# Query parts staged in full-width buffers and stacked by DMA with the keys; projection and value-bias staging buffers folded into existing memory

A Trainium2 kernel in raw Bass, reviewed for correctness before it was run.

## The reference

~~~python
import numpy as np
import jax
import jax.numpy as jnp
def _softmax(x, axis=-1):
    return jax.nn.softmax(x, axis=axis)
def _gelu(x):
    return jax.nn.gelu(x, approximate=True)
def _silu(x):
    return jax.nn.silu(x)
def _sigmoid(x):
    return jax.nn.sigmoid(x)
def _layernorm(x, axis=-1, eps=1e-05):
    m = jnp.mean(x, axis=axis, keepdims=True)
    v = jnp.var(x, axis=axis, keepdims=True)
    return (x - m) / jnp.sqrt(v + eps)
def _scatter_add(tgt, idx, src, axis=0):
    return tgt.at[idx].add(src)
def _segment_sum(src, seg, n):
    return jax.ops.segment_sum(src, seg, n)
kernel_name = 'mk_prb_d1_jaxref_r8_894094'
def setup_inputs(seed: int=0):
    np.random.seed(seed)
    _w = jnp.asarray
    def _L0_attn_setup():
        import jax, jax.numpy as jnp
        import numpy as np
        B, S, E, H, Dh = (2, 256, 128, 16, 64)
        key = jax.random.key(seed)
        ks = jax.random.split(key, 8)
        w = 0.02
        return {'x': jax.random.normal(ks[0], (B, S, E), jnp.float32), 'Wq': jax.random.normal(ks[1], (H, Dh, E), jnp.float32) * w, 'bq': jax.random.normal(ks[2], (H, Dh), jnp.float32) * w, 'Wk': jax.random.normal(ks[3], (H, Dh, E), jnp.float32) * w, 'bk': jax.random.normal(ks[4], (H, Dh), jnp.float32) * w, 'Wv': jax.random.normal(ks[5], (H, Dh, E), jnp.float32) * w, 'bv': jax.random.normal(ks[6], (H, Dh), jnp.float32) * w, 'proj': jax.random.normal(ks[7], (H * Dh, E), jnp.float32) * w}
    _L0_attn_in = _L0_attn_setup()
    def _L0_ffn_setup():
        import jax, jax.numpy as jnp
        import numpy as np
        B, C, D, O = (4, 512, 128, 128)
        PROJ = 32
        RANKS = [1, 2, 4, 8]
        E = len(RANKS)
        CLAMP_MAX = float(np.log(1.0 / 0.01))
        def _l2norm(v, axis):
            return v / jnp.maximum(jnp.linalg.norm(v, axis=axis, keepdims=True), 1e-12)
        key = jax.random.key(seed)
        ks = jax.random.split(key, 16)
        inp = {'x': jax.random.normal(ks[0], (B, C, D), dtype=jnp.float32), 'W': jax.random.normal(ks[1], (O, D), dtype=jnp.float32) / np.sqrt(D), 'Wp': jax.random.normal(ks[2], (PROJ, D), dtype=jnp.float32) / np.sqrt(D), 'bp': jnp.zeros((PROJ,), dtype=jnp.float32), 'sim': jax.random.normal(ks[3], (PROJ, E), dtype=jnp.float32) * 0.01, 'temp': jnp.full((1,), np.log(1.0 / 0.5), dtype=jnp.float32)}
        for i, r in enumerate(RANKS):
            inp[f'Wd{i}'] = jax.random.normal(ks[4 + 2 * i], (r, D), dtype=jnp.float32) / r
            inp[f'Wu{i}'] = jax.random.normal(ks[5 + 2 * i], (O, r), dtype=jnp.float32) * 0.01
        return inp
    _L0_ffn_in = _L0_ffn_setup()
    _d = {'L0_attn_x': _L0_attn_in['x'], 'L0_attn_Wq': _L0_attn_in['Wq'], 'L0_attn_bq': _L0_attn_in['bq'], 'L0_attn_Wk': _L0_attn_in['Wk'], 'L0_attn_bk': _L0_attn_in['bk'], 'L0_attn_Wv': _L0_attn_in['Wv'], 'L0_attn_bv': _L0_attn_in['bv'], 'L0_attn_proj': _L0_attn_in['proj'], 'L0_ffn_W': _L0_ffn_in['W'], 'L0_ffn_Wp': _L0_ffn_in['Wp'], 'L0_ffn_bp': _L0_ffn_in['bp'], 'L0_ffn_sim': _L0_ffn_in['sim'], 'L0_ffn_temp': _L0_ffn_in['temp'], 'L0_ffn_Wd0': _L0_ffn_in['Wd0'], 'L0_ffn_Wu0': _L0_ffn_in['Wu0'], 'L0_ffn_Wd1': _L0_ffn_in['Wd1'], 'L0_ffn_Wu1': _L0_ffn_in['Wu1'], 'L0_ffn_Wd2': _L0_ffn_in['Wd2'], 'L0_ffn_Wu2': _L0_ffn_in['Wu2'], 'L0_ffn_Wd3': _L0_ffn_in['Wd3'], 'L0_ffn_Wu3': _L0_ffn_in['Wu3']}
    _x0 = _d['L0_attn_x']
    _d['L0_attn_x'] = jax.random.normal(jax.random.fold_in(jax.random.key(seed), 1), (16, 512, 128), dtype=_x0.dtype)
    del _x0
    return _d
def reference(L0_attn_x, L0_attn_Wq, L0_attn_bq, L0_attn_Wk, L0_attn_bk, L0_attn_Wv, L0_attn_bv, L0_attn_proj, L0_ffn_W, L0_ffn_Wp, L0_ffn_bp, L0_ffn_sim, L0_ffn_temp, L0_ffn_Wd0, L0_ffn_Wu0, L0_ffn_Wd1, L0_ffn_Wu1, L0_ffn_Wd2, L0_ffn_Wu2, L0_ffn_Wd3, L0_ffn_Wu3):
    def _L0_attn_ref(x, Wq, bq, Wk, bk, Wv, bv, proj):
        import jax, jax.numpy as jnp
        import numpy as np
        B, S, E, H, Dh = (2, 256, 128, 16, 64)
        b, s, e = x.shape
        h, dh, _ = Wq.shape
        scale = jnp.sqrt(jnp.asarray(dh, x.dtype))
        q = jnp.einsum('bse,hde->bhsd', x, Wq) + bq[None, :, None, :]
        k = jnp.einsum('bse,hde->bhsd', x, Wk) + bk[None, :, None, :]
        v = jnp.einsum('bse,hde->bhsd', x, Wv) + bv[None, :, None, :]
        causal = jnp.triu(jnp.ones((s, s), bool), 1)
        scores = jnp.einsum('bhsd,bhtd->bhst', q, k) / scale
        scores = jnp.where(causal[None, None], -jnp.inf, scores)
        att = jax.nn.softmax(scores, axis=-1) / scale
        z = jnp.einsum('bhst,bhtd->bhsd', att, v)
        z = z.reshape(b, s, h * dh)
        return z @ proj
    def _L0_ffn_ref(x, W, Wp, bp, sim, temp, Wd0, Wu0, Wd1, Wu1, Wd2, Wu2, Wd3, Wu3):
        import jax, jax.numpy as jnp
        import numpy as np
        B, C, D, O = (4, 512, 128, 128)
        PROJ = 32
        RANKS = [1, 2, 4, 8]
        E = len(RANKS)
        CLAMP_MAX = float(np.log(1.0 / 0.01))
        def _l2norm(v, axis):
            return v / jnp.maximum(jnp.linalg.norm(v, axis=axis, keepdims=True), 1e-12)
        base = jnp.einsum('bcd,od->bco', x, W)
        xf = x.reshape(-1, x.shape[-1])
        proj = _l2norm(xf @ Wp.T + bp, axis=1)
        simn = _l2norm(sim, axis=0)
        scale = jnp.exp(jnp.minimum(temp, CLAMP_MAX))
        logits = proj @ simn * scale
        lw = jax.nn.softmax(logits, axis=1)
        top1 = jnp.argmax(lw, axis=1)
        ret = jnp.where(jnp.arange(E)[None, :] == top1[:, None], lw, 0.0)
        ret = ret.reshape(x.shape[0], x.shape[1], E)
        downs = (Wd0, Wd1, Wd2, Wd3)
        ups = (Wu0, Wu1, Wu2, Wu3)
        l = jnp.stack([jnp.einsum('bcr,or->bco', jnp.einsum('bcd,rd->bcr', x, d), u) for d, u in zip(downs, ups)], axis=2)
        res = jnp.sum(ret[..., None] * l, axis=2)
        return base + res
    x = L0_attn_x
    xn = _layernorm(x, axis=-1)
    x = x + _L0_attn_ref(xn, L0_attn_Wq, L0_attn_bq, L0_attn_Wk, L0_attn_bk, L0_attn_Wv, L0_attn_bv, L0_attn_proj) + _L0_ffn_ref(xn, L0_ffn_W, L0_ffn_Wp, L0_ffn_bp, L0_ffn_sim, L0_ffn_temp, L0_ffn_Wd0, L0_ffn_Wu0, L0_ffn_Wd1, L0_ffn_Wu1, L0_ffn_Wd2, L0_ffn_Wu2, L0_ffn_Wd3, L0_ffn_Wu3)
    return x
_drawn_inputs = setup_inputs
def setup_inputs(seed=0):
    import zlib
    import numpy as np
    out = dict(_drawn_inputs(seed))
    spreads = {'L0_ffn_bp': (0.0, 0.8)}
    factors = {'L0_attn_Wq': 8.0,
     'L0_attn_bq': 8.0,
     'L0_attn_Wk': 8.0,
     'L0_attn_bk': 8.0,
     'L0_attn_Wv': 8.0,
     'L0_attn_bv': 8.0,
     'L0_attn_proj': 8.0,
     'L0_ffn_Wp': 3.079,
     'L0_ffn_sim': 2.981,
     'L0_ffn_Wd0': 3.469,
     'L0_ffn_Wu0': 3.253,
     'L0_ffn_Wd1': 5.642,
     'L0_ffn_Wu1': 5.608,
     'L0_ffn_Wd2': 7.971,
     'L0_ffn_Wu2': 7.913,
     'L0_ffn_Wd3': 8.0,
     'L0_ffn_Wu3': 8.0}
    for name, (base, spread) in spreads.items():
        noise = np.random.default_rng([zlib.crc32(name.encode()), seed]).standard_normal(out[name].shape)
        drawn = base * np.exp(spread * noise) if base else spread * noise
        out[name] = jnp.asarray(drawn.astype(out[name].dtype))
    for name, factor in factors.items():
        out[name] = (out[name] * factor).astype(out[name].dtype)
    return out
~~~

## The kernel before

This version passed the check below.

Parts that the change does not touch are left out, as marked.

~~~python
from contextlib import ExitStack
import concourse.bass as bass
from concourse import mybir
F32 = mybir.dt.float32
F32R = mybir.dt.float32r
ALU = mybir.AluOpType
ACT = mybir.ActivationFunctionType
AX_X = mybir.AxisListType.X
P = 128
NBATCH, S, E = 16, 512, 128
H, DH = 16, 64
NPAIR = H // 2
NBLK = S // P
RANKS = (1, 2, 4, 8)
NEXP = len(RANKS)
RSUM = sum(RANKS)
PROJ = 32
NRD = PROJ + RSUM
RPAD = 48
PARTS, PART = 3, 32
LN_EPS = 1e-5
CLAMP_MAX = 4.605170185988092
L2_EPS = 1e-12
INV_SCALE = 1.0 / DH ** 0.5
MASKED = -1e30
HUGE = 3e38
UNITS = NPAIR * NBLK
OCT = 8
NOCT = H // OCT
OCT_PAIRS = OCT // 2
OCT_STEPS = OCT_PAIRS * NBLK
ROWS = S // H
LAG_T = 3
LAG_PV = (8, 10)
LAG_Z = (9, 11)
LAG_OUT = ((27, 31, 35, 39), (25, 27, 31, 35))
NROT = 4
JOBS = {}
LEAD = {"k": NBLK, "q": NBLK + 1}
# ... lines 40 to 45 left out
V_STEPS = (29, 30, 1, 5, 9, 13, 17, 21)
for _n, _s in enumerate(V_STEPS):
    JOBS[_s] = ("v", _n)
AHEAD = (25, 27, 28, 29, 30, 31)
KEY_STEPS = sorted(_s for _s in JOBS if JOBS[_s][0] == "k")
HI_KINDS = ("q", "k", "xt")
STEP_ROUTER, STEP_GATED = 6, 26
STEP_EVAC, STEP_BASE, STEP_OUT, STEP_FINAL, STEP_LORA = 20, 23, 22, 23, 29
STEPS_STATS, STEP_AGGR, STEP_VAR = (15, 19), 20, 21
STEP_PRODUCTS, STEP_UNORM, STEP_EXPERTS = 8, 12, 17
R_CHAIN = 20
R_FIRST = 23
def bank_of(s):
    return s % 2
def count_jobs(s, kinds=None):
    jobs = [j for j in JOBS if bank_of(j) == bank_of(s) and (kinds is None or JOBS[j][0] in kinds)]
    return len([j for j in jobs if j in AHEAD]) + len([j for j in jobs if j <= s]), len(jobs)
class Counts:
# ... lines 64 to 81 left out
    def oct(self, o):
        return self.at(NOCT, o + 1)
    def job(self, s, back=0):
        n, per_batch = count_jobs(s)
        return self.at(per_batch, n - back * per_batch)
    def hi(self, s, back=0):
        n, per_batch = count_jobs(s, HI_KINDS)
        return self.at(per_batch, n - back * per_batch)
# ... lines 90 to 92 left out
def wait(eng, semaphore, value):
    if not isinstance(value, int) or value > 0:
        eng.wait_ge(semaphore, value)
def own(h):
    return slice(DH * h, DH * h + DH)
def other(h):
    return own(1 - h)
def width(s):
    return P * (s % NBLK + 1)
def build(nc, x, Wq, bq, Wk, bk, Wv, bv, proj, W, Wp, bp, sim, temp, Wd, Wu, out):
    with ExitStack() as ctx:
        def sb(name, shape, dt=F32):
            return ctx.enter_context(nc.sbuf_tensor(name, shape, dt))
        def psum(name):
            return ctx.enter_context(nc.psum_tensor(name, [P, S], F32))
        def sem(name):
            return ctx.enter_context(nc.semaphore(name))
        scores = [psum(f"scores{h}") for h in range(2)]
        ptp = [psum(f"ptp{h}") for h in range(2)]
        zp = psum("zp")
        outp = psum("outp")
        jobp = [psum(f"jobp{n}") for n in range(2)]
        weight_banks = [*scores, *ptp, zp, outp]
        w_hi = [sb(f"w_hi{n}", [P, H * DH], F32R) for n in range(3)]
        w_lo = [sb(f"w_lo{n}", [P, H * DH], F32R) for n in range(3)]
        projs = sb("projs", [P, NPAIR, E])
        proj_hi = sb("proj_hi", [P, NPAIR, E], F32R)
        proj_lo = sb("proj_lo", [P, NPAIR, E], F32R)
        small_in = sb("small_in", [P, 3, P])
        bqk_in = sb("bqk_in", [2 * NPAIR, P])
        wt_hi = sb("wt_hi", [P, E], F32R)
        wt_lo = sb("wt_lo", [P, E], F32R)
        wrd = sb("wrd", [P, NRD])
        up_parts = sb("up_parts", [P, PARTS, PART], F32R)
        wut = sb("wut", [PARTS * PART, E], F32R)
        bqk = sb("bqk", [P, 2 * NPAIR])
        bv_b = sb("bv_b", [P, H * DH])
        bv8 = sb("bv8", [P, H * DH])
        bp_b = sb("bp_b", [P, PROJ])
        sim_b = sb("sim_b", [P, PROJ, NEXP])
        sim_sq = sb("sim_sq", [P, PROJ, NEXP])
        sim_unit = sb("sim_unit", [P, NEXP, PROJ])
        simn = sb("simn", [P, NEXP, PROJ])
        sim_norm = sb("sim_norm", [P, 4, NEXP])
        temp_b = sb("temp_b", [P, 1])
        temp_c = sb("temp_c", [P, 1])
        gate_scale = sb("gate_scale", [P, 1])
        ident = sb("ident", [P, P])
        mask = sb("mask", [P, S])
# ... lines 142 to 145 left out
        eps = sb("eps", [P, NBLK])
        var_eps = sb("var_eps", [P, NBLK])
        rstd = sb("rstd", [P, NBLK])
        xc = sb("xc", [P, NBLK, E])
        xn = sb("xn", [P, NBLK, E])
        xt = sb("xt", [P, S])
        xt_hi = sb("xt_hi", [P, S], F32R)
        xt_lo = sb("xt_lo", [P, S], F32R)
        xres = sb("xres", [P, NBLK, E])
        osb = sb("osb", [P, NBLK, E])
        q_parts = sb("q_parts", [P, 2, 2, S], F32R)
        k_twice = sb("k_twice", [P, 2, 2, S], F32R)
        k_hi = sb("k_hi", [P, 2, S], F32R)
        k_lo = sb("k_lo", [P, 2, S], F32R)
        v_sb = sb("v_sb", [P, NBLK, H * DH])
        sm = sb("sm", [P, 2, 2, S])
        nmax = sb("nmax", [P, NROT, 2])
        den = sb("den", [P, NROT, 2])
        rden = sb("rden", [P, NROT, 2])
        prob = sb("prob", [P, NROT, 2, S])
        pt = sb("pt", [P, 2, 2, NBLK, S])
        w_in = [pt[:, n // 2, n % 2, 0:2, :].rearrange("p a (c e) -> p (a c) e", e=E) for n in range(3)]
        z_hi = sb("z_hi", [P, 2, NPAIR, OCT, ROWS], F32R)
        z_lo = sb("z_lo", [P, 2, NPAIR, OCT, ROWS], F32R)
        y_t = sb("y_t", [P, S])
        u = sb("u", [P, NBLK, PROJ])
        dn = sb("dn", [P, NBLK, RSUM])
        usq = sb("usq", [P, NBLK, PROJ])
        unorm = sb("unorm", [P, 4, NBLK])
        uprod = sb("uprod", [P, NBLK, NEXP, PROJ])
        lg = sb("lg", [P, 7, NBLK, NEXP])
        row = sb("row", [P, 5, NBLK])
        gated = sb("gated", [P, NBLK, RSUM])
        gated_parts = sb("gated_parts", [P, NBLK, PARTS, PART], F32R)
        gated_t = sb("gated_t", [PARTS * PART, S], F32R)
        w_loaded = [sem(f"w_loaded{n}") for n in range(3)]
        bqk_loaded = sem("bqk_loaded")
        proj_loaded = sem("proj_loaded")
        proj_split = sem("proj_split")
        bv_loaded = sem("bv_loaded")
        sim_loaded = sem("sim_loaded")
        small_loaded = sem("small_loaded")
        xin_loaded = sem("xin_loaded")
        xres_loaded = sem("xres_loaded")
        out_stored = sem("out_stored")
        zeroed = sem("zeroed")
        k_copied = sem("k_copied")
        consts_ready = sem("consts_ready")
        wbank_ready = sem("wbank_ready")
        w_hi_ready = sem("w_hi_ready")
        w_lo_ready = sem("w_lo_ready")
        up_ready = sem("up_ready")
        bqk_bank_ready = sem("bqk_bank_ready")
        bqk_ready = sem("bqk_ready")
        small_bank_ready = sem("small_bank_ready")
        small_ready = sem("small_ready")
        setup_chain = sem("setup_chain")
        simsq_ready = sem("simsq_ready")
        simnorm_ready = sem("simnorm_ready")
# ... lines 205 to 236 left out
        def z_views(p, h):
            half = zp[:, S // 2 * h:S // 2 * (h + 1)].rearrange("p (r c) -> p c r", c=NPAIR)
            o, head = p // OCT_PAIRS % 2, 2 * (p % OCT_PAIRS) + h
            return z_hi[:, o, :, head, :], half, z_lo[:, o, :, head, :]
        block = ctx.enter_context(nc.Block())
        n_small = 3 + 2 * NEXP
        @block.sync
        def _(sp):
            def tok(t):
                return t.rearrange("(n p) e -> p n e", p=P)
            sp.dma_start(xin[:], tok(x[0])).then_inc(xin_loaded, 16)
            def load_weights(n, w):
                sp.dma_start(w_in[n], w.rearrange("(c a) d e -> (a d) c e", a=2)).then_inc(w_loaded[n], 16)
            load_weights(0, Wq)
            for n, t in enumerate((bq, bk)):
                sp.dma_start(bqk_in[NPAIR * n:NPAIR * (n + 1), :],
                             t.rearrange("(c a) d -> c (a d)", a=2)).then_inc(bqk_loaded, 16)
            load_weights(1, Wk)
            sp.dma_start(sim_b[:].rearrange("p a b -> p (a b)"),
                         sim.rearrange("a b -> (a b)").partition_broadcast(P)).then_inc(sim_loaded, 16)
            sp.dma_start(temp_b[:], temp.partition_broadcast(P)).then_inc(sim_loaded, 16)
            load_weights(2, Wv)
            sp.dma_start(bv_b[:], bv.rearrange("h d -> (h d)").partition_broadcast(P)).then_inc(bv_loaded, 16)
            sp.dma_start(small_in[:, 0, :], W).then_inc(small_loaded, 16)
            sp.dma_start(small_in[0:PROJ, 1, :], Wp).then_inc(small_loaded, 16)
            r0 = 0
            for n, r in enumerate(RANKS):
                sp.dma_start(small_in[PROJ + r0:PROJ + r0 + r, 1, :], Wd[n]).then_inc(small_loaded, 16)
                sp.dma_start(small_in[:, 2, r0:r0 + r], Wu[n]).then_inc(small_loaded, 16)
                r0 += r
            sp.dma_start(bp_b[:], bp.partition_broadcast(P)).then_inc(small_loaded, 16)
            sp.dma_start(projs[:], proj.rearrange("(c p) e -> p c e", p=P)).then_inc(proj_loaded, 16)
            def rows(t, b):
                if isinstance(b, int):
                    return tok(t[b])
                return t[bass.ds(b, 1), :, :].rearrange("o (n p) e -> p (o n) e", p=P)
            def copy_keys(c, s):
                n = JOBS[s][1]
                sp.wait_ge(job_hi[bank_of(s)], c.hi(s))
                for h in range(2):
                    for half in (own(h), other(h)):
                        sp.dma_start(k_twice[half, h, n % 2, :].bitcast(F32),
                                     k_hi[own(h), n % 2, :].bitcast(F32)).then_inc(k_copied, 16)
            def batch(b):
                c = Counts(sp, b)
                first, last = b == 0 if isinstance(b, int) else False, b is last_batch
                if not last:
                    sp.wait_ge(xn_ready, c.at(1, 1))
                    sp.dma_start(xin[:], rows(x, b + 1)).then_inc(xin_loaded, 16)
                for s in KEY_STEPS:
                    if s < STEP_FINAL:
                        copy_keys(c, s)
                if not first:
                    sp.wait_ge(final_ready, c.at(1, 0))
                    sp.dma_start(rows(out, b - 1), osb[:]).then_inc(out_stored, 16)
                    sp.wait_ge(out_stored, c.at(16, 0))
                sp.dma_start(xres[:], rows(x, b)).then_inc(xres_loaded, 16)
                for s in KEY_STEPS:
                    if s >= STEP_FINAL and not (last and s in AHEAD):
                        copy_keys(c, s)
            last_batch = NBATCH - 1
            copy_keys(Counts(sp, -1), KEY_STEPS[-1])
            batch(0)
            with sp.Fori(1, last_batch) as b:
                batch(b)
            batch(last_batch)
            sp.wait_ge(final_ready, NBATCH)
            sp.dma_start(tok(out[last_batch]), osb[:]).then_inc(out_stored, 16)
            sp.wait_ge(out_stored, 16 * NBATCH)
        @block.gpsimd
        def _(pool):
            nc.gpsimd.memset(ident[:], 0.0).then_inc(zeroed, 1)
            nc.gpsimd.memset(mask[:], 0.0).then_inc(zeroed, 1)
            nc.gpsimd.memset(power[:, 0, :], -0.5).then_inc(zeroed, 1)
            nc.gpsimd.memset(power[:, 1, :], 0.5).then_inc(zeroed, 1)
            nc.gpsimd.memset(gated_parts[:].bitcast(F32), 0.0).then_inc(zeroed, 1)
            nc.gpsimd.memset(up_parts[:].bitcast(F32), 0.0).then_inc(zeroed, 1)
            pool.wait_ge(zeroed, 6)
            nc.gpsimd.affine_select(out=ident[:], in_=ident[:], compare_op=ALU.not_equal, fill=1.0,
                                    base=0, pattern=[[-1, P]], channel_multiplier=1).then_inc(consts_ready, 1)
            for odd in range(2):
                pool.wait_ge(consts_ready, 1 + odd)
                diagonal = mask[64 * odd:64 * odd + 64, S - P:S]
                nc.gpsimd.affine_select(out=diagonal, in_=diagonal, compare_op=ALU.is_ge, fill=MASKED,
                                        base=odd, pattern=[[-1, P]], channel_multiplier=2).then_inc(consts_ready, 1)
            def layernorm(c):
                pool.wait_ge(var_ready, c.at(1, 2))
                nc.gpsimd.tensor_tensor(rstd[:], var_eps[:], power[:, 0, :], ALU.pow).then_inc(rstd_ready, 1)
                nc.gpsimd.tensor_tensor(xc[:], xin[:], meanvar[:, :, 0:1].to_broadcast([P, NBLK, E]), ALU.subtract)\
                    .then_inc(ln_centred, 1)
                pool.wait_ge(ln_centred, c.at(1, 2))
                pool.wait_ge(rstd_ready, c.at(1, 2))
                nc.gpsimd.tensor_tensor(xn[:], xc[:], rstd[:].unsqueeze(2).to_broadcast([P, NBLK, E]), ALU.mult)\
                    .then_inc(xn_ready, 1)
            pool.wait_ge(consts_ready, 3)
            layernorm(Counts(pool, -1))
            pool.wait_ge(proj_loaded, 16)
            nc.gpsimd.tensor_copy(proj_hi[:], projs[:]).then_inc(proj_split, 1)
            pool.wait_ge(proj_split, 1)
            nc.gpsimd.tensor_tensor(proj_lo[:], projs[:], proj_hi[:].bitcast(F32), ALU.subtract).then_inc(proj_split, 1)
            pool.wait_ge(simsq_ready, 1)
            nc.gpsimd.tensor_tensor(sim_norm[:, 1, :], sim_norm[:, 0, :], power[:, 1, 0:NEXP], ALU.pow)\
                .then_inc(simnorm_ready, 1)
            def normalise(c, s):
                pool.wait_ge(r_ready, c.unit(s))
                for h in range(2):
                    part = prob[:, s % NROT, h, 0:width(s)]
                    scale = rden[:, s % NROT, h:h + 1].to_broadcast([P, width(s)])
                    nc.gpsimd.tensor_tensor(part, part, scale, ALU.mult).then_inc(pn_ready, 1)
            def batch(b, last):
                c = Counts(pool, b)
                for s in range(UNITS):
                    if s == STEP_UNORM:
                        pool.wait_ge(unorm_ready, c.at(1, 1))
                        nc.gpsimd.tensor_tensor(unorm[:, 1, :], unorm[:, 0, :], power[:, 1, :], ALU.pow)\
                            .then_inc(unorm_root, 1)
                    if s == STEP_PRODUCTS:
                        pool.wait_ge(simn_ready, 1)
                        pool.wait_ge(job_done[bank_of(STEP_ROUTER)], c.job(STEP_ROUTER))
                        nc.gpsimd.tensor_tensor(usq[:], u[:], u[:], ALU.mult)
                        nc.gpsimd.tensor_tensor(uprod[:], u[:].unsqueeze(2).to_broadcast([P, NBLK, NEXP, PROJ]),
                                                simn[:].unsqueeze(1).to_broadcast([P, NBLK, NEXP, PROJ]), ALU.mult)\
                            .then_inc(products_ready, 1)
                    normalise(c, s)
# ... lines 361 to 367 left out
        def _(act):
            def weights(n):
                for bank in (2 * n, 2 * n + 1):
                    act.wait_ge(wbank_ready, bank + 1)
                    nc.scalar.activation(w_hi[n][:, S * (bank % 2):S * (bank % 2) + S], weight_banks[bank][:], ACT.Copy)\
                        .then_inc(w_hi_ready, 1)
            def job(c, s, back=0):
                kind, n = JOBS[s]
                bank = bank_of(s)
                if kind not in HI_KINDS:
                    return
                act.wait_ge(job_ready[bank], c.job(s, back))
                if kind == "xt":
                    nc.scalar.activation(xt_hi[:], jobp[bank][:], ACT.Copy)
                    nc.scalar.activation(xt[:], jobp[bank][:], ACT.Copy).then_inc(job_hi[bank], 1)
                elif kind == "k":
                    nc.scalar.activation(k_hi[:, n % 2, :], jobp[bank][:], ACT.Identity,
                                         bias=bqk[:, NPAIR + n:NPAIR + n + 1]).then_inc(job_hi[bank], 1)
                else:
                    for h in range(2):
                        done = nc.scalar.activation(q_parts[own(h), h, n % 2, :], jobp[bank][own(h), :],
                                                    ACT.Identity, bias=bqk[own(h), n:n + 1])
                    done.then_inc(job_hi[bank], 1)
            def evacuate_z(c, p, h):
                act.wait_ge(pv_ready, c.values(p, h))
                if p % OCT_PAIRS == 0 and h == 0:
                    wait(act, o_ready, c.oct(p // OCT_PAIRS - 2))
                nc.scalar.activation(*z_views(p, h)[0:2], ACT.Copy).then_inc(z_hi_ready, 1)
            def evacuate_sum(c):
                act.wait_ge(o_ready, c.at(NOCT, 0))
                nc.scalar.activation(y_t[:], outp[:], ACT.Copy).then_inc(y_copied, 1)
            def exponentials(c, s):
                for h in range(2):
                    act.wait_ge(sm_ready, c.head(s, h))
                    wait(act, t_ready, c.head(s - NROT, h))
                    nc.scalar.activation(prob[:, s % NROT, h, 0:width(s)], sm[:, s % 2, h, 0:width(s)], ACT.Exp,
                                         bias=nmax[:, s % NROT, h:h + 1], scale=-1.0,
                                         accum_out=den[:, s % NROT, h:h + 1]).then_inc(p_ready, 1)
            def evacuate_pt(c, s):
                act.wait_ge(t_ready, c.head(s, 0))
                i, p = s % NBLK, s // NBLK
                if i == 0:
                    wait(act, pv_ready, c.values(p - 2, 0))
                src = ptp[0][:, 0:width(s)].rearrange("p (j q) -> p j q", q=P)
                nc.scalar.activation(pt[:, p % 2, 0, 0:i + 1, P * i:P * i + P], src, ACT.Copy)\
                    .then_inc(pt_ready[0], 1)
            weights(0)
# ... lines 415 to 455 left out
        def _(dve):
            def statistics(c, half):
                dve.wait_ge(xin_loaded, c.at(16, 32))
                for n in range(2 * half, 2 * half + 2):
                    last = nc.vector.bn_stats(stats[:, n, :], xin[:, n, :])
                if half == 1:
                    last.then_inc(ln_chain, 1)
            def aggregates(c):
# ... lines 464 to 467 left out
                last.then_inc(ln_chain, 1)
            def variances(c):
                dve.wait_ge(ln_chain, c.at(2, 4))
                nc.vector.tensor_tensor(var_eps[:], meanvar[:, :, 1], eps[:], ALU.add).then_inc(var_ready, 1)
            def job(c, s, back=0):
                kind, n = JOBS[s]
                bank = bank_of(s)
                src = jobp[bank]
                if kind in HI_KINDS:
                    dve.wait_ge(job_hi[bank], c.hi(s, back))
                else:
                    dve.wait_ge(job_ready[bank], c.job(s, back))
                if kind == "k":
                    done = nc.vector.scalar_tensor_tensor(
                        out=k_lo[:, n % 2, :], in0=src[:], scalar=bqk[:, NPAIR + n:NPAIR + n + 1],
                        in1=k_hi[:, n % 2, :].bitcast(F32), op0=ALU.add, op1=ALU.subtract)
                elif kind == "q":
                    for h in range(2):
                        done = nc.vector.scalar_tensor_tensor(
                            out=q_parts[other(h), h, n % 2, :], in0=src[own(h), :], scalar=bqk[own(h), n:n + 1],
                            in1=q_parts[own(h), h, n % 2, :].bitcast(F32), op0=ALU.add, op1=ALU.subtract)
                elif kind == "xt":
                    done = nc.vector.tensor_tensor(xt_lo[:], src[:], xt_hi[:].bitcast(F32), ALU.subtract)
                elif kind == "v":
                    cols = slice(S * (n // NBLK), S * (n // NBLK) + S)
                    done = nc.vector.scalar_tensor_tensor(
                        out=v_sb[:, n % NBLK, cols], in0=src[:], scalar=INV_SCALE, in1=bv8[:, cols],
                        op0=ALU.mult, op1=ALU.add)
                elif kind == "router":
                    rd = src[:, 0:NBLK * RPAD].rearrange("p (n r) -> p n r", r=RPAD)
                    nc.vector.tensor_tensor(u[:], rd[:, :, 0:PROJ],
                                            bp_b[:].unsqueeze(1).to_broadcast([P, NBLK, PROJ]), ALU.add)
                    done = nc.vector.tensor_copy(dn[:], rd[:, :, PROJ:NRD])
                else:
                    done = nc.vector.tensor_copy(gated_t[:], src[0:PARTS * PART, :])
                done.then_inc(job_done[bank], 1)
            before = Counts(dve, -1)
            for half in range(2):
                statistics(before, half)
            aggregates(before)
            variances(before)
            links = [0]
            def link(ins):
                links[0] += 1
                ins.then_inc(setup_chain, 1)
                dve.wait_ge(setup_chain, links[0])
            def weights(n):
                for bank in (2 * n, 2 * n + 1):
                    dve.wait_ge(w_hi_ready, bank + 1)
                    cols = slice(S * (bank % 2), S * (bank % 2) + S)
                    nc.vector.tensor_tensor(w_lo[n][:, cols], weight_banks[bank][:], w_hi[n][:, cols].bitcast(F32),
                                            ALU.subtract).then_inc(w_lo_ready, 1)
            weights(0)
            dve.wait_ge(bqk_bank_ready, 1)
            nc.vector.tensor_copy(bqk[:], jobp[0][:, 0:2 * NPAIR]).then_inc(bqk_ready, 1)
            weights(1)
            for s in AHEAD:
                job(before, s)
                if JOBS[s][0] == "xt":
                    weights(2)
                    dve.wait_ge(sim_loaded, 32)
                    nc.vector.tensor_scalar(temp_c[:], temp_b[:], CLAMP_MAX, None, ALU.min).then_inc(temp_ready, 1)
                if JOBS[s][0] == "k":
                    dve.wait_ge(bv_loaded, 16)
                    link(nc.vector.tensor_scalar(bv8[:], bv_b[:], INV_SCALE, None, ALU.mult))
            dve.wait_ge(small_loaded, 16 * n_small)
            up = small_in[:, 2, 0:RSUM]
            nc.vector.tensor_copy(up_parts[:, 0, 0:RSUM], up)
            link(nc.vector.tensor_copy(up_parts[:, 1, 0:RSUM], up))
            nc.vector.tensor_tensor(up_parts[:, 2, 0:RSUM], up, up_parts[:, 0, 0:RSUM].bitcast(F32), ALU.subtract)\
                .then_inc(up_ready, 1)
            link(nc.vector.tensor_tensor(sim_sq[:], sim_b[:], sim_b[:], ALU.mult))
            nc.vector.tensor_reduce(sim_norm[:, 0, :], sim_sq[:].rearrange("p a b -> p b a"), AX_X, ALU.add)\
                .then_inc(simsq_ready, 1)
            def rest():
                dve.wait_ge(small_bank_ready, 1)
                link(nc.vector.tensor_copy(wt_hi[:], zp[:, 0:P]))
                nc.vector.tensor_tensor(wt_lo[:], zp[:, 0:P], wt_hi[:].bitcast(F32), ALU.subtract).then_inc(small_ready, 1)
                nc.vector.tensor_copy(wrd[:], zp[:, P:P + NRD]).then_inc(small_ready, 1)
                nc.vector.tensor_copy(wut[:], zp[0:PARTS * PART, 2 * P:3 * P]).then_inc(small_ready, 1)
                dve.wait_ge(simnorm_ready, 1)
                link(nc.vector.tensor_scalar(sim_norm[:, 2, :], sim_norm[:, 1, :], L2_EPS, None, ALU.max))
                link(nc.vector.reciprocal(sim_norm[:, 3, :], sim_norm[:, 2, :]))
                link(nc.vector.tensor_tensor(sim_unit[:], sim_b[:].rearrange("p a b -> p b a"),
                                             sim_norm[:, 3, :].unsqueeze(2).to_broadcast([P, NEXP, PROJ]), ALU.mult))
                dve.wait_ge(gate_scale_ready, 1)
                nc.vector.tensor_scalar(simn[:], sim_unit[:], gate_scale[:, 0:1], None, ALU.mult).then_inc(simn_ready, 1)
            def reciprocals(c, s):
                dve.wait_ge(p_ready, c.head(s, 1))
# ... lines 557 to 568 left out
            def evacuate_pt(c, s):
# ... lines 570 to 573 left out
                src = ptp[1][:, 0:width(s)].rearrange("p (j q) -> p j q", q=P)
                nc.vector.tensor_copy(pt[:, p % 2, 1, 0:i + 1, P * i:P * i + P], src).then_inc(pt_ready[1], 1)
            def low_z(c, p, h):
                dve.wait_ge(z_hi_ready, c.values(p, h))
                high, half, low = z_views(p, h)
                nc.vector.tensor_tensor(low, half, high.bitcast(F32), ALU.subtract).then_inc(z_ready, 1)
            def final(c):
                dve.wait_ge(y_ready, c.at(1, 0))
                dve.wait_ge(xres_loaded, c.at(16, 0))
                nc.vector.tensor_tensor(osb[:].rearrange("p n e -> p (n e)"), jobp[bank_of(STEP_OUT)][:],
                                        xres[:].rearrange("p n e -> p (n e)"), ALU.add).then_inc(final_ready, 1)
            def router(c, t):
                def prior(n):
# ... lines 587 to 592 left out
                if t == 0:
                    dve.wait_ge(products_ready, c.at(1, 1))
                    nc.vector.tensor_reduce(unorm[:, 0, :], usq[:], AX_X, ALU.add).then_inc(unorm_ready, 1)
                    nc.vector.tensor_reduce(lg[:, 0, :, :], uprod[:], AX_X, ALU.add).then_inc(r_chain, 1)
                if t == 4:
                    dve.wait_ge(unorm_root, c.at(1, 1))
                    nc.vector.tensor_scalar(unorm[:, 2, :], unorm[:, 1, :], L2_EPS, None, ALU.max).then_inc(r_chain, 1)
                if t == 5:
                    prior(2)
# ... lines 602 to 613 left out
                if t == 13:
                    dve.wait_ge(lg_exp, c.at(1, 1))
                    nc.vector.tensor_reduce(row[:, 1, :], exps, AX_X, ALU.add).then_inc(r_chain, 1)
                if t == 14:
                    prior(6)
                    nc.vector.reciprocal(row[:, 2, :], row[:, 1, :]).then_inc(r_chain, 1)
                if t == 15:
                    prior(7)
                    nc.vector.tensor_tensor(weights, exps, over_experts(row[:, 2, :]), ALU.mult).then_inc(r_chain, 1)
                if t == 16:
                    prior(8)
# ... lines 625 to 639 left out
                if t == 25:
                    prior(17)
                    nc.vector.tensor_tensor(routed, weights, chosen, ALU.mult).then_inc(r_chain, 1)
                if t == 26:
                    prior(18)
# ... lines 645 to 702 left out
        def _(pe):
            def job(c, s):
                kind, n = JOBS[s]
                bank = bank_of(s)
                dst = jobp[bank]
                if s == STEP_OUT + 2:
                    wait(pe, final_ready, c.at(1, 0))
                wait(pe, job_done[bank], c.job(s) - 1)
                if kind in ("q", "k"):
                    w = 0 if kind == "q" else 1
# ... lines 713 to 731 left out
                else:
                    pe.wait_ge(gated_ready, c.at(1, 1))
                    for i in range(NBLK):
                        done = nc.tensor.transpose(dst[0:PARTS * PART, P * i:P * i + P],
                                                   gated_parts[:, i, :, :].rearrange("p a b -> p (a b)").bitcast(F32),
                                                   ident[:])
                done.then_inc(job_ready[bank], 1)
            def weights(n):
                pe.wait_ge(w_loaded[n], 16)
# ... lines 741 to 751 left out
            for s in AHEAD:
# ... lines 753 to 755 left out
                if kind == "k":
                    pe.wait_ge(w_lo_ready, 4)
                    pe.wait_ge(bqk_ready, 1)
                if kind == "v":
                    pe.wait_ge(w_lo_ready, 6)
                job(Counts(pe, -1), s)
                if kind == "xt":
                    weights(2)
            def rest():
                pe.wait_ge(small_loaded, 16 * n_small)
                nc.tensor.transpose(zp[:, 0:P], small_in[:, 0, :], ident[:])
                nc.tensor.transpose(zp[:, P:P + NRD], small_in[0:NRD, 1, :], ident[0:NRD, 0:NRD])
                pe.wait_ge(up_ready, 1)
                nc.tensor.transpose(zp[0:PARTS * PART, 2 * P:3 * P],
                                    up_parts[:].rearrange("p a b -> p (a b)").bitcast(F32), ident[:])\
                    .then_inc(small_bank_ready, 1)
            def score(c, s):
                i, p = s % NBLK, s // NBLK
                if i == 0:
                    for ahead in LEAD.values():
                        js = (s - ahead) % UNITS
                        pe.wait_ge(job_done[bank_of(js)], c.job(js, back=int(s < ahead)))
                    pe.wait_ge(k_copied, c.at(64 * NPAIR, 64 * (p + 1)))
                queries = slice(P * i, P * i + P)
                for h in range(2):
                    wait(pe, sm_ready, c.head(s - 1, h))
                    nc.tensor.matmul(scores[h][:, 0:width(s)], q_parts[:, h, p % 2, queries],
                                     k_twice[:, h, p % 2, 0:width(s)], start=True, stop=False)
                for h in range(2):
                    nc.tensor.matmul(scores[h][:, 0:width(s)], q_parts[own(h), h, p % 2, queries],
                                     k_lo[own(h), p % 2, 0:width(s)], start=False, stop=True).then_inc(s_ready, 1)
            def transpose(c, s):
                for h in range(2):
                    pe.wait_ge(pn_ready, c.head(s, h))
                    wait(pe, pt_ready[h], c.unit(s - 1))
                    for j in range(s % NBLK + 1):
                        done = nc.tensor.transpose(ptp[h][:, P * j:P * j + P], prob[:, s % NROT, h, P * j:P * j + P],
                                                   ident[:])
                    done.then_inc(t_ready, 1)
            def values(c, p, h):
                pe.wait_ge(pt_ready[h], c.unit(NBLK * p + NBLK - 1))
                wait(pe, z_ready, c.values(p, h) - 1)
                if h == 0 and p in (0, NPAIR // 2):
                    for bank in range(2):
                        made = [js for js in V_STEPS[:4] if js not in AHEAD] if p == 0 else V_STEPS[4:]
                        made = [js for js in made if bank_of(js) == bank]
                        if made:
                            pe.wait_ge(job_done[bank], c.job(max(made)))
                col = DH * (2 * (p % NPAIR) + h)
                z0 = S // 2 * h
                for j in reversed(range(NBLK)):
                    for odd in range(2):
                        seen = pt[:, p % 2, h, j, :].rearrange("p (i t q) -> p i t q", t=2, q=P // 2)[:, j:, odd, :]
                        done = nc.tensor.matmul(zp[DH * odd:DH * odd + DH, z0 + P // 2 * j:z0 + S // 2],
                                                v_sb[:, j, col:col + DH], seen, start=j == NBLK - 1, stop=j == 0,
                                                skip_group_check=True)
                done.then_inc(pv_ready, 1)
            def project(c, o, quarter):
                pe.wait_ge(z_ready, c.values(OCT_PAIRS * (o + 1) - 1, 1))
                pe.wait_ge(proj_split, 2)
                cols = OCT * ROWS * (o % NOCT)
                for n in range(NPAIR // 4 * quarter, NPAIR // 4 * (quarter + 1)):
# ... lines 818 to 820 left out
                if quarter == 3:
                    done.then_inc(o_ready, 1)
            def base(c):
                wait(pe, y_copied, c.at(1, 0))
# ... lines 825 to 827 left out
            def lora(c):
                pe.wait_ge(job_done[bank_of(STEP_GATED)], c.job(STEP_GATED))
                nc.tensor.matmul(outp[:], wut[:], gated_t[:], start=False, stop=False, skip_group_check=True)
            def transpose_sum(c, tail):
                bank = bank_of(STEP_OUT)
                if not tail:
                    pe.wait_ge(job_done[bank], c.job(STEP_OUT))
                pe.wait_ge(y_copied, c.at(1, 0))
                for i in range(NBLK):
                    cols = slice(P * i, P * i + P)
                    done = nc.tensor.transpose(jobp[bank][:, cols], y_t[:, cols], ident[:])
                done.then_inc(y_ready, 1)
            def step(c, s, first=False, last=False, tail=False):
                if not tail:
# ... lines 842 to 877 left out
_INS = ["x", "Wq", "bq", "Wk", "bk", "Wv", "bv", "proj"]
_FFN = ["W", "Wp", "bp", "sim", "temp"]
_NAMES = ([f"L0_attn_{n}" for n in _INS] + [f"L0_ffn_{n}" for n in _FFN]
          + [f"L0_ffn_Wd{n}" for n in range(NEXP)] + [f"L0_ffn_Wu{n}" for n in range(NEXP)])
def kernel(**inputs):
# ... lines 883 to 888 left out
    for name in _NAMES:
        a = _np.ascontiguousarray(inputs[name])
        arrays[f"in_{name}_dram"] = a
        args.append(nc.dram_tensor(f"in_{name}_dram", a.shape, _mybir.dt.from_np(a.dtype), kind="ExternalInput").ap())
    out = nc.dram_tensor("out_0_dram", (NBATCH, S, E), F32, kind="ExternalOutput").ap()
# ... lines 894 to 897 left out
~~~

## The change

The query job now runs like the key job. ScalarE writes one full-width rounded `q_hi`, VectorE writes one full-width residue `q_lo`, and SP DMAs place the halves into `q_parts` beside the copies into `k_twice`. This replaces two half-width instructions per engine with one, and a single `qk_copied` count of 128 per head pair covers all eight copies. To pay for the two new buffers, `projs` borrows the unused fourth quarter of `pt` during setup, and `bv` is loaded into `bv8` and scaled in place.

~~~diff
--- before.py
+++ after.py
@@ -114,9 +114,8 @@
         jobp = [psum(f"jobp{n}") for n in range(2)]
         weight_banks = [*scores, *ptp, zp, outp]
         w_hi = [sb(f"w_hi{n}", [P, H * DH], F32R) for n in range(3)]
         w_lo = [sb(f"w_lo{n}", [P, H * DH], F32R) for n in range(3)]
-        projs = sb("projs", [P, NPAIR, E])
         proj_hi = sb("proj_hi", [P, NPAIR, E], F32R)
         proj_lo = sb("proj_lo", [P, NPAIR, E], F32R)
         small_in = sb("small_in", [P, 3, P])
         bqk_in = sb("bqk_in", [2 * NPAIR, P])
@@ -125,9 +124,8 @@
         wrd = sb("wrd", [P, NRD])
         up_parts = sb("up_parts", [P, PARTS, PART], F32R)
         wut = sb("wut", [PARTS * PART, E], F32R)
         bqk = sb("bqk", [P, 2 * NPAIR])
-        bv_b = sb("bv_b", [P, H * DH])
         bv8 = sb("bv8", [P, H * DH])
         bp_b = sb("bp_b", [P, PROJ])
         sim_b = sb("sim_b", [P, PROJ, NEXP])
         sim_sq = sb("sim_sq", [P, PROJ, NEXP])
@@ -154,8 +152,10 @@
         xres = sb("xres", [P, NBLK, E])
         osb = sb("osb", [P, NBLK, E])
         q_parts = sb("q_parts", [P, 2, 2, S], F32R)
         k_twice = sb("k_twice", [P, 2, 2, S], F32R)
+        q_hi = sb("q_hi", [P, 2, S], F32R)
+        q_lo = sb("q_lo", [P, 2, S], F32R)
         k_hi = sb("k_hi", [P, 2, S], F32R)
         k_lo = sb("k_lo", [P, 2, S], F32R)
         v_sb = sb("v_sb", [P, NBLK, H * DH])
         sm = sb("sm", [P, 2, 2, S])
@@ -163,9 +163,9 @@
         den = sb("den", [P, NROT, 2])
         rden = sb("rden", [P, NROT, 2])
         prob = sb("prob", [P, NROT, 2, S])
         pt = sb("pt", [P, 2, 2, NBLK, S])
-        w_in = [pt[:, n // 2, n % 2, 0:2, :].rearrange("p a (c e) -> p (a c) e", e=E) for n in range(3)]
+        *w_in, projs = [pt[:, n // 2, n % 2, 0:2, :].rearrange("p a (c e) -> p (a c) e", e=E) for n in range(4)]
         z_hi = sb("z_hi", [P, 2, NPAIR, OCT, ROWS], F32R)
         z_lo = sb("z_lo", [P, 2, NPAIR, OCT, ROWS], F32R)
         y_t = sb("y_t", [P, S])
         u = sb("u", [P, NBLK, PROJ])
@@ -188,9 +188,9 @@
         xin_loaded = sem("xin_loaded")
         xres_loaded = sem("xres_loaded")
         out_stored = sem("out_stored")
         zeroed = sem("zeroed")
-        k_copied = sem("k_copied")
+        qk_copied = sem("qk_copied")
         consts_ready = sem("consts_ready")
         wbank_ready = sem("wbank_ready")
         w_hi_ready = sem("w_hi_ready")
         w_lo_ready = sem("w_lo_ready")
@@ -255,48 +255,53 @@
             sp.dma_start(sim_b[:].rearrange("p a b -> p (a b)"),
                          sim.rearrange("a b -> (a b)").partition_broadcast(P)).then_inc(sim_loaded, 16)
             sp.dma_start(temp_b[:], temp.partition_broadcast(P)).then_inc(sim_loaded, 16)
             load_weights(2, Wv)
-            sp.dma_start(bv_b[:], bv.rearrange("h d -> (h d)").partition_broadcast(P)).then_inc(bv_loaded, 16)
+            sp.dma_start(bv8[:], bv.rearrange("h d -> (h d)").partition_broadcast(P)).then_inc(bv_loaded, 16)
             sp.dma_start(small_in[:, 0, :], W).then_inc(small_loaded, 16)
             sp.dma_start(small_in[0:PROJ, 1, :], Wp).then_inc(small_loaded, 16)
             r0 = 0
             for n, r in enumerate(RANKS):
                 sp.dma_start(small_in[PROJ + r0:PROJ + r0 + r, 1, :], Wd[n]).then_inc(small_loaded, 16)
                 sp.dma_start(small_in[:, 2, r0:r0 + r], Wu[n]).then_inc(small_loaded, 16)
                 r0 += r
             sp.dma_start(bp_b[:], bp.partition_broadcast(P)).then_inc(small_loaded, 16)
-            sp.dma_start(projs[:], proj.rearrange("(c p) e -> p c e", p=P)).then_inc(proj_loaded, 16)
+            sp.dma_start(projs, proj.rearrange("(c p) e -> p c e", p=P)).then_inc(proj_loaded, 16)
             def rows(t, b):
                 if isinstance(b, int):
                     return tok(t[b])
                 return t[bass.ds(b, 1), :, :].rearrange("o (n p) e -> p (o n) e", p=P)
-            def copy_keys(c, s):
-                n = JOBS[s][1]
+            def copy(dst, src):
+                sp.dma_start(dst.bitcast(F32), src.bitcast(F32)).then_inc(qk_copied, 16)
+            def stack(c, s):
+                n, back = JOBS[s][1], int(s == 0)
+                sp.wait_ge(job_done[bank_of(s - 1)], c.job((s - 1) % UNITS, back))
+                for h in range(2):
+                    copy(q_parts[own(h), h, n % 2, :], q_hi[own(h), n % 2, :])
+                    copy(q_parts[other(h), h, n % 2, :], q_lo[own(h), n % 2, :])
                 sp.wait_ge(job_hi[bank_of(s)], c.hi(s))
                 for h in range(2):
                     for half in (own(h), other(h)):
-                        sp.dma_start(k_twice[half, h, n % 2, :].bitcast(F32),
-                                     k_hi[own(h), n % 2, :].bitcast(F32)).then_inc(k_copied, 16)
+                        copy(k_twice[half, h, n % 2, :], k_hi[own(h), n % 2, :])
             def batch(b):
                 c = Counts(sp, b)
                 first, last = b == 0 if isinstance(b, int) else False, b is last_batch
                 if not last:
                     sp.wait_ge(xn_ready, c.at(1, 1))
                     sp.dma_start(xin[:], rows(x, b + 1)).then_inc(xin_loaded, 16)
                 for s in KEY_STEPS:
                     if s < STEP_FINAL:
-                        copy_keys(c, s)
+                        stack(c, s)
                 if not first:
                     sp.wait_ge(final_ready, c.at(1, 0))
                     sp.dma_start(rows(out, b - 1), osb[:]).then_inc(out_stored, 16)
                     sp.wait_ge(out_stored, c.at(16, 0))
                 sp.dma_start(xres[:], rows(x, b)).then_inc(xres_loaded, 16)
                 for s in KEY_STEPS:
                     if s >= STEP_FINAL and not (last and s in AHEAD):
-                        copy_keys(c, s)
+                        stack(c, s)
             last_batch = NBATCH - 1
-            copy_keys(Counts(sp, -1), KEY_STEPS[-1])
+            stack(Counts(sp, -1), KEY_STEPS[-1])
             batch(0)
             with sp.Fori(1, last_batch) as b:
                 batch(b)
             batch(last_batch)
@@ -330,11 +335,11 @@
                     .then_inc(xn_ready, 1)
             pool.wait_ge(consts_ready, 3)
             layernorm(Counts(pool, -1))
             pool.wait_ge(proj_loaded, 16)
-            nc.gpsimd.tensor_copy(proj_hi[:], projs[:]).then_inc(proj_split, 1)
+            nc.gpsimd.tensor_copy(proj_hi[:], projs).then_inc(proj_split, 1)
             pool.wait_ge(proj_split, 1)
-            nc.gpsimd.tensor_tensor(proj_lo[:], projs[:], proj_hi[:].bitcast(F32), ALU.subtract).then_inc(proj_split, 1)
+            nc.gpsimd.tensor_tensor(proj_lo[:], projs, proj_hi[:].bitcast(F32), ALU.subtract).then_inc(proj_split, 1)
             pool.wait_ge(simsq_ready, 1)
             nc.gpsimd.tensor_tensor(sim_norm[:, 1, :], sim_norm[:, 0, :], power[:, 1, 0:NEXP], ALU.pow)\
                 .then_inc(simnorm_ready, 1)
             def normalise(c, s):
@@ -379,16 +384,12 @@
                 act.wait_ge(job_ready[bank], c.job(s, back))
                 if kind == "xt":
                     nc.scalar.activation(xt_hi[:], jobp[bank][:], ACT.Copy)
                     nc.scalar.activation(xt[:], jobp[bank][:], ACT.Copy).then_inc(job_hi[bank], 1)
-                elif kind == "k":
-                    nc.scalar.activation(k_hi[:, n % 2, :], jobp[bank][:], ACT.Identity,
-                                         bias=bqk[:, NPAIR + n:NPAIR + n + 1]).then_inc(job_hi[bank], 1)
                 else:
-                    for h in range(2):
-                        done = nc.scalar.activation(q_parts[own(h), h, n % 2, :], jobp[bank][own(h), :],
-                                                    ACT.Identity, bias=bqk[own(h), n:n + 1])
-                    done.then_inc(job_hi[bank], 1)
+                    dst, col = (q_hi, n) if kind == "q" else (k_hi, NPAIR + n)
+                    nc.scalar.activation(dst[:, n % 2, :], jobp[bank][:], ACT.Identity, bias=bqk[:, col:col + 1])\
+                        .then_inc(job_hi[bank], 1)
             def evacuate_z(c, p, h):
                 act.wait_ge(pv_ready, c.values(p, h))
                 if p % OCT_PAIRS == 0 and h == 0:
                     wait(act, o_ready, c.oct(p // OCT_PAIRS - 2))
@@ -476,17 +477,13 @@
                 if kind in HI_KINDS:
                     dve.wait_ge(job_hi[bank], c.hi(s, back))
                 else:
                     dve.wait_ge(job_ready[bank], c.job(s, back))
-                if kind == "k":
+                if kind in ("q", "k"):
+                    hi, lo, col = (q_hi, q_lo, n) if kind == "q" else (k_hi, k_lo, NPAIR + n)
                     done = nc.vector.scalar_tensor_tensor(
-                        out=k_lo[:, n % 2, :], in0=src[:], scalar=bqk[:, NPAIR + n:NPAIR + n + 1],
-                        in1=k_hi[:, n % 2, :].bitcast(F32), op0=ALU.add, op1=ALU.subtract)
-                elif kind == "q":
-                    for h in range(2):
-                        done = nc.vector.scalar_tensor_tensor(
-                            out=q_parts[other(h), h, n % 2, :], in0=src[own(h), :], scalar=bqk[own(h), n:n + 1],
-                            in1=q_parts[own(h), h, n % 2, :].bitcast(F32), op0=ALU.add, op1=ALU.subtract)
+                        out=lo[:, n % 2, :], in0=src[:], scalar=bqk[:, col:col + 1],
+                        in1=hi[:, n % 2, :].bitcast(F32), op0=ALU.add, op1=ALU.subtract)
                 elif kind == "xt":
                     done = nc.vector.tensor_tensor(xt_lo[:], src[:], xt_hi[:].bitcast(F32), ALU.subtract)
                 elif kind == "v":
                     cols = slice(S * (n // NBLK), S * (n // NBLK) + S)
@@ -528,9 +525,9 @@
                     dve.wait_ge(sim_loaded, 32)
                     nc.vector.tensor_scalar(temp_c[:], temp_b[:], CLAMP_MAX, None, ALU.min).then_inc(temp_ready, 1)
                 if JOBS[s][0] == "k":
                     dve.wait_ge(bv_loaded, 16)
-                    link(nc.vector.tensor_scalar(bv8[:], bv_b[:], INV_SCALE, None, ALU.mult))
+                    link(nc.vector.tensor_scalar(bv8[:], bv8[:], INV_SCALE, None, ALU.mult))
             dve.wait_ge(small_loaded, 16 * n_small)
             up = small_in[:, 2, 0:RSUM]
             nc.vector.tensor_copy(up_parts[:, 0, 0:RSUM], up)
             link(nc.vector.tensor_copy(up_parts[:, 1, 0:RSUM], up))
@@ -774,9 +771,9 @@
                 if i == 0:
                     for ahead in LEAD.values():
                         js = (s - ahead) % UNITS
                         pe.wait_ge(job_done[bank_of(js)], c.job(js, back=int(s < ahead)))
-                    pe.wait_ge(k_copied, c.at(64 * NPAIR, 64 * (p + 1)))
+                    pe.wait_ge(qk_copied, c.at(128 * NPAIR, 128 * (p + 1)))
                 queries = slice(P * i, P * i + P)
                 for h in range(2):
                     wait(pe, sm_ready, c.head(s - 1, h))
                     nc.tensor.matmul(scores[h][:, 0:width(s)], q_parts[:, h, p % 2, queries],
~~~

## The check

The check is the build for the chip, then a run in the instruction-level simulator with its race detector on. The run must end, and the outputs must be finite and agree with the reference within bounds. The ways it can end:

A. it passes
B. a data race: two accesses to the same memory (SBUF, PSUM or DRAM) that nothing orders, a PSUM bank conflict among them
C. a semaphore race: a wait that different increments can meet, or an increment or clear that is not ordered with a wait and can change what the wait sees
D. deadlock or hang: instructions wait on each other for ever, whether the build finds the cycle, the simulator stops, or the run times out
E. NaN or inf turns up in an output or on the way
F. wrong values: finite, but they differ from the reference by more than the check allows
G. a read of memory that was never written or still holds another tile's data, or an access out of bounds
H. the build refuses the kernel: no space, an operand or instruction that the hardware rules do not allow, or a check of the builder such as low-precision accumulation
I. the chip stops the program with an error

## The review, before the run

**Space and aliases.** `projs` and `bv_b` free 4 KiB each per partition, and `q_hi` and `q_lo` take 4 KiB each, so the total is unchanged.
- `projs` is `pt[:, 1, 1, 0:2, :]`, viewed as [128, 8, 128] and disjoint from the three `w_in` views.
- Its first overwrite is VectorE's `evacuate_pt` for pair 1. That waits on a transpose, which waits on `pn_ready`. GpSimd raises `pn_ready` only after both `proj_split` instructions in its in-order stream, so this is safe.
- `bv8` is scaled in place once, because AHEAD holds one key step (28). It follows `bv_loaded` and is closed by `link`. Safe.

**Values and layout.** `q_parts[own(h)]` gets `q_hi[own(h)]`, and `q_parts[other(h)]` gets `q_lo[own(h)]`, the same contents as before. The bias columns are `n` and `NPAIR + n`. Both DMA sides are bitcast to F32, as `k_twice` already was, so there is no cast. Safe.

**Job counts.** Queries for pair n run at step (4n−5) mod 32 and keys at (4n−4) mod 32, so `s - 1` names the same pair.
- For `s == 0`, `bank_of(-1)` is 1 and `c.job(31, 1)` gives 4 in batch 0. That equals the four odd AHEAD jobs 25, 27, 29 and 31.
- For the call with batch −1 and step 28, job 27 gives 2. Correct.
- `job_hi` still rises once per query job.

**Reuse of slots.** Query job p+1 runs at step 4p−1. The old code wrote `q_parts` straight from that job and passed, so PE must issue `score(4p-1)` before that job. The new DMAs into the slot therefore follow the last reads of pair p−1. `q_hi` and `q_lo` are rewritten at step 4n+3, after `score(4n)` has waited for the copies of pair n, provided that wait means what it says.

**Deadlock.** SP still takes pairs in order, with the output store between steps 20 and 24. PE waits for SP's copies only at `i == 0` scores, and the jobs feeding those copies lie earlier in PE's stream. No cycle found.

**The `qk_copied` wait.** This deserves the least trust. `pe.wait_ge(qk_copied, c.at(128 * NPAIR, 128 * (p + 1)))` expects exactly the eight copies of each pair up to p.

In the old version the copies for pair p+1 waited for key job p+1 at step 4p. PE issues that job after `score(4p)` has passed its wait, so no later increment could exist at the wait.

Now `stack` issues four query copies as soon as `job_done[bank_of(s - 1)]` shows query job p+1. That job runs at step 4p−1, before `score(4p)`. SP never waits on `qk_copied`, so at the first score (p = 0 in batch 0) nothing makes the key copies of pair p finish first.

At `score(4p)` with p = 0 in batch 0, up to 128(p+1) + 64 increments may have been issued. Suppose pairs before p are complete (128p), the query copies of p are complete (64), the query copies of p+1 are complete (64), and no key copy of p has landed. The sum is 128(p+1), and PE reads `k_twice` before it is written.

It arises at the first score. The copies for pair 0 are issued for step 28. SP then needs only AHEAD job 31 to issue pair 1's query copies, while `score(0)` waits for 128.

The Trainium skill's page "DMA: Bandwidth & Descriptors" says completion is not FIFO per issuing engine. It also says DMAs in flight that share a semaphore can fill each other's count. The kernel's other DMA semaphores avoid this: `w_loaded` has one per weight, and `small_loaded` is waited on only at its full total.

Simulated timing probably lands the key copies in time, so values would likely agree. The objection would be to the wait itself. The change passes only if the detector treats one queue's completions as ordered.

**Chances.** A 0.19, B 0.07, C 0.68, D 0.02, E 0.005, F 0.015, G 0.01, H 0.01, I 0.00.

Forecast: C

## The result

The version failed with a semaphore race.

~~~text
SemaphoreRace: PE (I-4068) waits for semaphore $113 qk_copied >= 128, which can be met by SP (I-74) (incremented it to 16), SP (I-75) (incremented it to 32), SP (I-76) (incremented it to 48), SP (I-77) (incremented it to 64), SP (I-79) (incremented it to 80), SP (I-80) (incremented it to 96), SP (I-81) (incremented it to 112), SP (I-82) (incremented it to 128) and also by SP (I-77) (incremented it to 64), SP (I-79) (incremented it to 80), SP (I-80) (incremented it to 96), SP (I-81) (incremented it to 112), SP (I-82) (incremented it to 128), SP (I-86) (incremented it to 144), SP (I-87) (incremented it to 160), SP (I-88) (incremented it to 176): on hardware the wait may pass after either.
~~~

## The repair

A later version passed the same check. Against the failing version:

~~~diff
--- before.py
+++ after.py
@@ -183,19 +183,19 @@
         proj_loaded = sem("proj_loaded")
         proj_split = sem("proj_split")
         bv_loaded = sem("bv_loaded")
         sim_loaded = sem("sim_loaded")
         small_loaded = sem("small_loaded")
         xin_loaded = sem("xin_loaded")
         xres_loaded = sem("xres_loaded")
         out_stored = sem("out_stored")
         zeroed = sem("zeroed")
-        qk_copied = sem("qk_copied")
+        qk_copied = [sem(f"qk_copied{n}") for n in range(2)]
         consts_ready = sem("consts_ready")
         wbank_ready = sem("wbank_ready")
         w_hi_ready = sem("w_hi_ready")
         w_lo_ready = sem("w_lo_ready")
         up_ready = sem("up_ready")
         bqk_bank_ready = sem("bqk_bank_ready")
         bqk_ready = sem("bqk_ready")
         small_bank_ready = sem("small_bank_ready")
         small_ready = sem("small_ready")
@@ -264,30 +264,30 @@
                 sp.dma_start(small_in[PROJ + r0:PROJ + r0 + r, 1, :], Wd[n]).then_inc(small_loaded, 16)
                 sp.dma_start(small_in[:, 2, r0:r0 + r], Wu[n]).then_inc(small_loaded, 16)
                 r0 += r
             sp.dma_start(bp_b[:], bp.partition_broadcast(P)).then_inc(small_loaded, 16)
             sp.dma_start(projs, proj.rearrange("(c p) e -> p c e", p=P)).then_inc(proj_loaded, 16)
             def rows(t, b):
                 if isinstance(b, int):
                     return tok(t[b])
                 return t[bass.ds(b, 1), :, :].rearrange("o (n p) e -> p (o n) e", p=P)
-            def copy(dst, src):
-                sp.dma_start(dst.bitcast(F32), src.bitcast(F32)).then_inc(qk_copied, 16)
+            def copy(n, dst, src):
+                sp.dma_start(dst.bitcast(F32), src.bitcast(F32)).then_inc(qk_copied[n % 2], 16)
             def stack(c, s):
                 n, back = JOBS[s][1], int(s == 0)
                 sp.wait_ge(job_done[bank_of(s - 1)], c.job((s - 1) % UNITS, back))
                 for h in range(2):
-                    copy(q_parts[own(h), h, n % 2, :], q_hi[own(h), n % 2, :])
-                    copy(q_parts[other(h), h, n % 2, :], q_lo[own(h), n % 2, :])
+                    copy(n, q_parts[own(h), h, n % 2, :], q_hi[own(h), n % 2, :])
+                    copy(n, q_parts[other(h), h, n % 2, :], q_lo[own(h), n % 2, :])
                 sp.wait_ge(job_hi[bank_of(s)], c.hi(s))
                 for h in range(2):
                     for half in (own(h), other(h)):
-                        copy(k_twice[half, h, n % 2, :], k_hi[own(h), n % 2, :])
+                        copy(n, k_twice[half, h, n % 2, :], k_hi[own(h), n % 2, :])
             def batch(b):
                 c = Counts(sp, b)
                 first, last = b == 0 if isinstance(b, int) else False, b is last_batch
                 if not last:
                     sp.wait_ge(xn_ready, c.at(1, 1))
                     sp.dma_start(xin[:], rows(x, b + 1)).then_inc(xin_loaded, 16)
                 for s in KEY_STEPS:
                     if s < STEP_FINAL:
                         stack(c, s)
@@ -766,19 +766,19 @@
                 nc.tensor.transpose(zp[0:PARTS * PART, 2 * P:3 * P],
                                     up_parts[:].rearrange("p a b -> p (a b)").bitcast(F32), ident[:])\
                     .then_inc(small_bank_ready, 1)
             def score(c, s):
                 i, p = s % NBLK, s // NBLK
                 if i == 0:
                     for ahead in LEAD.values():
                         js = (s - ahead) % UNITS
                         pe.wait_ge(job_done[bank_of(js)], c.job(js, back=int(s < ahead)))
-                    pe.wait_ge(qk_copied, c.at(128 * NPAIR, 128 * (p + 1)))
+                    pe.wait_ge(qk_copied[p % 2], c.at(64 * NPAIR, 128 * (p // 2 + 1)))
                 queries = slice(P * i, P * i + P)
                 for h in range(2):
                     wait(pe, sm_ready, c.head(s - 1, h))
                     nc.tensor.matmul(scores[h][:, 0:width(s)], q_parts[:, h, p % 2, queries],
                                      k_twice[:, h, p % 2, 0:width(s)], start=True, stop=False)
                 for h in range(2):
                     nc.tensor.matmul(scores[h][:, 0:width(s)], q_parts[own(h), h, p % 2, queries],
                                      k_lo[own(h), p % 2, 0:width(s)], start=False, stop=True).then_inc(s_ready, 1)
             def transpose(c, s):
~~~

## Why

**The lines.** One semaphore counts every copy: `sp.dma_start(dst.bitcast(F32), src.bitcast(F32)).then_inc(qk_copied, 16)`. PE tests it with `pe.wait_ge(qk_copied, c.at(128 * NPAIR, 128 * (p + 1)))`. With no wait on `qk_copied` in SP's own stream, that total means "the eight copies of every pair up to p" only if no copy of pair p+1 can have been issued yet. The change broke that condition by adding query copies at the head of `stack`, gated by `sp.wait_ge(job_done[bank_of(s - 1)], c.job((s - 1) % UNITS, back))`.

**Why the gate is too early.** `LEAD = {"k": NBLK, "q": NBLK + 1}` puts the key job of pair p+1 at step 4p and its query job at step 4p−1. Pair 1's query job is therefore step 31, and 31 is in `AHEAD`, so it is done during setup. SP never waits on `qk_copied`. It can issue pair 1's query copies while pair 0's are still in flight and PE has not passed its first wait.

**The message.** SP's order is `stack(Counts(sp, -1), KEY_STEPS[-1])`, then `batch(0)`. Taking one instruction per call, the numbers fit:
- I-74 to I-77 are pair 0's query copies, I-78 is the `job_hi` wait, and I-79 to I-82 are pair 0's key copies. These raise the count from 16 to 128.
- I-83 and I-84 are the `xn_ready` wait and the `xin` load, and I-85 is the next `job_done` wait.
- I-86, I-87 and I-88 are the first three of pair 1's query copies, at 144, 160 and 176.

The waited value 128 fits p = 0 in batch 0, the first score. The intended set is the eight copies of pair 0. The second set is I-77, I-79 to I-82 and I-86 to I-88, again eight increments of 16. It lacks I-74, I-75 and I-76. Those write `q_parts[own(0), 0, 0, :]`, `q_parts[other(0), 0, 0, :]` and `q_parts[own(1), 1, 0, :]`. The first score's `h = 0` matmul reads the first two, and its `h = 1` matmul reads the third.

**Why the earlier version passed.** The copies of pair p+1 waited only for `job_hi` of key job p+1, at step 4p. Its passing run fits a PE order in which that job follows the wait in `score(4p)`. The body of `step` is left out, so this order is inferred.

**The repair.** All its lines serve one purpose. `qk_copied = [sem(f"qk_copied{n}") for n in range(2)]` and the new argument of `copy` give each pair parity its own counter. PE waits for `qk_copied[p % 2]` at `c.at(64 * NPAIR, 128 * (p // 2 + 1))`. Four pairs of 128 make 512 per batch, which is 64 × 8.

The next increments on the same counter belong to pair p+2. They need its query job, at step 4p+3, three steps after the wait in `score(4p)` if PE takes its steps in order, which is again inferred. This holds over the batch edge: pair 6 waits at step 24 and the next batch's pair 0 has its query job at 27; pair 7 waits at 28 and the next pair 1 has its query job at 31.

In that order, only the counted copies can have been issued on that counter at each wait, so the full total again proves that all of them landed. This is a cure, not a silencing. The buffer changes (`projs` in `pt`, `bv8` scaled in place, `q_hi` and `q_lo`) stay as they were and passed.

**Not settled.** The message does not show why the second set keeps I-77 or omits the fourth query copy of pair 1. It also does not show whether any run of the failing version read wrong data.

## On a chip

It could do harm on a chip: PE could read `q_parts` or `k_twice` before pair p's copies land, and give wrong scores without an error. This rests on the Trainium skill's page "DMA: Bandwidth & Descriptors", which says completion is not FIFO per issuing engine and reports stale reads measured on trn2 when two DMAs in flight shared a semaphore. Whether this kernel's timing would ever let it happen is not shown.

## The review in hindsight

The review was right and chose the right letter. The deciding step was to ask what may already have been issued when PE waits: "SP then needs only AHEAD job 31 to issue pair 1's query copies, while `score(0)` waits for 128." It tied this to the missing order on SP's side ("SP never waits on `qk_copied`") and set it against the old version, where the later copies hung on a job that comes after the wait.

One detail was narrower than the fault. The review's worked case has none of pair p's key copies landed and all four query copies of pair p+1 landed, and says "nothing makes the key copies of pair p finish first". The tool's second set has all the key copies landed and three of pair 0's query copies missing. Any of the eight can be stood in for. The hedge that the version passes "only if the detector treats one queue's completions as ordered" is answered by the message: the copies all come from SP, and the tool does not treat them as ordered.

## What to carry to other kernels

When DMAs are added to a stream that counts on one semaphore, list every increment that can have been issued by the time of each wait. If its value is less than that whole sum, check whether a later copy could stand in for a counted one: it can unless the later copy is issued only after the counted ones have landed, because DMA completions from one issuing engine are not FIFO. Moving a copy's trigger one step earlier can let the next group's increments in front of the current group's wait, even when every total still adds up. Here one semaphore per pair parity restored the meaning of the count, because the next copies on the same counter come after PE's wait; check that order wherever a counter is reused.
